# A change to a kernel

A Trainium2 kernel in Tile. Each change is traced through the code before it is run; then its result is given, and at the end why.

## The reference

~~~python
import numpy as np
import jax
import jax.numpy as jnp
def _softmax(x, axis=-1):
    return jax.nn.softmax(x, axis=axis)
def _gelu(x):
    return jax.nn.gelu(x, approximate=True)
def _silu(x):
    return jax.nn.silu(x)
def _sigmoid(x):
    return jax.nn.sigmoid(x)
def _layernorm(x, axis=-1, eps=1e-05):
    m = jnp.mean(x, axis=axis, keepdims=True)
    v = jnp.var(x, axis=axis, keepdims=True)
    return (x - m) / jnp.sqrt(v + eps)
def _scatter_add(tgt, idx, src, axis=0):
    return tgt.at[idx].add(src)
def _segment_sum(src, seg, n):
    return jax.ops.segment_sum(src, seg, n)
kernel_name = 'mk_cond_resid_d1_seqx_r2_4806c4'
def setup_inputs(seed: int=0):
    np.random.seed(seed)
    _w = jnp.asarray
    def _rec_inputs():
        import jax
        import jax.numpy as jnp
        _rk = jax.random.key(seed)
        x = 0.000341 + 1 * jax.random.normal(jax.random.fold_in(_rk, 1), (4, 1024, 512), jnp.float32)
        _lenS = 1024 - jax.random.randint(jax.random.fold_in(_rk, 7), (4,), 0, max(1, 1024 // 4) + 1, jnp.int32)
        _lenS2 = 1024 - jax.random.randint(jax.random.fold_in(_rk, 8), (4,), 0, max(1, 1024 // 4) + 1, jnp.int32)
        cond_512 = -0.003599 + 1.01223 * jax.random.normal(jax.random.fold_in(_rk, 11), (4, 256), jnp.float32)
        return (x, cond_512)
    x, cond_512 = _rec_inputs()
    def _L0_cond_setup():
        import jax, jax.numpy as jnp
        import numpy as np
        B, L, D = (8, 1024, 512)
        key = jax.random.key(seed)
        k0, k1, k2, k3 = jax.random.split(key, 4)
        hidden0 = jax.random.normal(k0, (B, D // 2), dtype=jnp.float32)
        hidden1 = jax.random.normal(k1, (B, D // 2), dtype=jnp.float32)
        x = jax.random.normal(k2, (B, L, D), dtype=jnp.float32)
        W = jax.random.normal(k3, (3 * D, D), dtype=jnp.float32) * (1.0 / np.sqrt(3 * D))
        b = jnp.zeros((D,), dtype=jnp.float32)
        return {'hidden0': hidden0, 'hidden1': hidden1, 'x': x, 'W': W, 'b': b}
    _L0_cond_all = _L0_cond_setup()
    _L0_cond_in = {k: v for k, v in _L0_cond_all.items() if k in ('W', 'b')}
    del _L0_cond_all
    return {'x': x, 'cond_512': cond_512, 'L0_cond_W': _L0_cond_in['W'], 'L0_cond_b': _L0_cond_in['b']}
def reference(x, cond_512, L0_cond_W, L0_cond_b):
    import jax
    import jax.numpy as jnp
    def _L0_cond_ref(hidden0, hidden1, x, W, b):
        import jax, jax.numpy as jnp
        import numpy as np
        B, L, D = (8, 1024, 512)
        hidden = jnp.concatenate([hidden0, hidden1], axis=-1)
        x_mean = jnp.mean(x, axis=1, keepdims=True)
        ones_L = jnp.ones((1, L, 1), dtype=x.dtype)
        fused = jnp.concatenate([x, x_mean * ones_L, hidden[:, None, :] * ones_L], axis=-1)
        relation = jax.nn.relu(jnp.einsum('bld,do->blo', fused, W) + b)
        return relation
    x = x + _L0_cond_ref(cond_512, cond_512, x, L0_cond_W, L0_cond_b)
    return x
_drawn_inputs = setup_inputs
def setup_inputs(seed=0):
    import zlib
    import numpy as np
    out = dict(_drawn_inputs(seed))
    spreads = {'L0_cond_b': (0.0, 0.1)}
    factors = {}
    for name, (base, spread) in spreads.items():
        noise = np.random.default_rng([zlib.crc32(name.encode()), seed]).standard_normal(out[name].shape)
        drawn = base * np.exp(spread * noise) if base else spread * noise
        out[name] = jnp.asarray(drawn.astype(out[name].dtype))
    for name, factor in factors.items():
        out[name] = (out[name] * factor).astype(out[name].dtype)
    return out
~~~

## The kernel

This version passes the check below.

~~~python
from contextlib import ExitStack
import concourse.bass as bass
import concourse.tile as tile
from concourse import mybir
from concourse.masks import make_identity
from concourse._compat import with_exitstack
F32 = mybir.dt.float32
F32R = mybir.dt.float32r
BF16 = mybir.dt.bfloat16
AF = mybir.ActivationFunctionType
ALU = mybir.AluOpType
AX = mybir.AxisListType
PSUM = bass.MemoryType.PSUM
N_WARM = 11
@with_exitstack
def kernel_body(
    ctx: ExitStack,
    tc: tile.TileContext,
    x: bass.AP,
    cond: bass.AP,
    W: bass.AP,
    b: bass.AP,
    out: bass.AP,
):
    nc = tc.nc
    B, L, D = x.shape
    H = cond.shape[1]
    P = 128
    Q = 32
    NQ = P // Q
    J = D // P
    KH = H // P
    T = 512
    NB = T // Q
    GR = L // T
    NG = B * GR
    HT = T // 2
    HB = NB // 2
    NZ = 6
    LEAD = 11
    const = ctx.enter_context(tc.tile_pool(name="const", bufs=1))
    zpool = ctx.enter_context(tc.tile_pool(name="zpool", bufs=NZ))
    spool = ctx.enter_context(tc.tile_pool(name="spool", bufs=J + LEAD))
    small = ctx.enter_context(tc.tile_pool(name="small", bufs=2))
    rpool = ctx.enter_context(tc.tile_pool(name="rpool", bufs=4))
    opool = ctx.enter_context(tc.tile_pool(name="opool", bufs=2))
    ps_o = ctx.enter_context(tc.tile_pool(name="ps_o", bufs=6, space=PSUM))
    ps_x = ctx.enter_context(tc.tile_pool(name="ps_x", bufs=2, space=PSUM))
    ctx.enter_context(tc.manual_schedule())
    xv = x.rearrange("r (g n t) (i d) -> (r g) i t n d", t=Q, n=NB, i=NQ)
    ov = out.rearrange("r (g n t) (i d) -> (r g) i t n d", t=Q, n=NB, i=NQ)
    Wv = W.rearrange("(s i j a) o -> s i a j o", i=NQ, j=J, a=Q)
    def quarter(i):
        return slice(i * Q, (i + 1) * Q)
    ident = const.tile([P, P], F32, name="ident")
    make_identity(nc, ident)
    zs = {}
    def load_x(g, n0=0, n1=NB, engines=(nc.sync,) * 4):
        if g not in zs:
            zs[g] = zpool.tile([P, NB, P], F32, tag="z", name=f"z{g}")
        for i in range(NQ):
            engines[i].dma_start(out=zs[g][quarter(i), n0:n1], in_=xv[g, i, :, n0:n1])
    def load_w(w, s, j0=0, j1=J, engines=(nc.sync,) * 4):
        for i in range(NQ):
            engines[i].dma_start(out=w[quarter(i), j0:j1], in_=Wv[s, i, :, j0:j1])
    both = (nc.sync, nc.sync, nc.scalar, nc.scalar)
    w_x = const.tile([P, J, D], F32, name="w_x")
    w_mean = const.tile([P, J, D], F32, name="w_mean")
    load_x(0, 0, HB, both)
    load_w(w_x, 0, 0, J // 2, both)
    load_w(w_x, 0, J // 2, J)
    c_sb = const.tile([B, H], F32, name="c_sb")
    nc.gpsimd.dma_start(out=c_sb, in_=cond)
    bT = const.tile([P, J], F32, name="bT")
    for i in range(NQ):
        nc.gpsimd.dma_start(
            out=bT[quarter(i)], in_=b.rearrange("(i j a) -> i a j", i=NQ, j=J)[i]
        )
    load_x(0, HB, NB)
    load_x(1)
    load_w(w_mean, 1)
    w_cond = const.tile([P, 2, KH * D], F32, name="w_cond")
    nc.sync.dma_start(
        out=w_cond.rearrange("p s (h o) -> p s h o", h=KH),
        in_=W[2 * D : 3 * D].rearrange("(s h p) o -> p s h o", p=P, h=KH),
    )
    for g in range(2, NZ):
        load_x(g)
    warm = const.tile([P, T], BF16, name="warm")
    nc.vector.memset(warm, 0.0)
    ones = const.tile([P, 1], F32, name="ones")
    nc.vector.memset(ones, 1.0)
    table_warm = const.tile([P, 1], F32, name="table_warm")
    nc.scalar.activation(table_warm, ones, AF.Relu)
    pw = ps_x.tile([P, T], F32, tag="aux", name="pw")
    pt = pw[:, : KH * B].rearrange("p (h b) -> p h b", h=KH)
    cT = const.tile([P, KH, B], F32, name="cT")
    def warm_up(n):
        for _ in range(n):
            nc.tensor.matmul(
                pw[:, KH * B :], lhsT=warm[:, :P], rhs=warm[:, KH * B :], start=True, stop=True
            )
    warm_up(N_WARM - 4)
    for h in range(KH):
        nc.tensor.matmul(
            pt[:, h, :], lhsT=c_sb[:, h * P : (h + 1) * P], rhs=ident[:B, :B],
            start=True, stop=True,
        )
    warm_up(4)
    quarters = const.tile([P, NQ, Q], F32, name="quarters")
    w_hi = const.tile([P, J, D], F32R, name="w_hi")
    w_lo = const.tile([P, J, D], F32R, name="w_lo")
    def given(t):
        return t.rearrange("p (i c a) -> p c i a", i=NQ, c=J)
    def reordered(t):
        return t.rearrange("p (c i a) -> p c i a", c=J, i=NQ)
    def split_w_hi(eng, j):
        out_, in_ = reordered(w_hi[:, j, :]), given(w_x[:, j, :])
        if eng is nc.scalar:
            eng.activation(out_, in_, AF.Copy)
        else:
            eng.tensor_copy(out_, in_)
    def split_w_lo(eng, j):
        eng.tensor_tensor(
            reordered(w_lo[:, j, :]),
            given(w_x[:, j, :]),
            reordered(w_hi[:, j, :].bitcast(F32)),
            ALU.subtract,
        )
    xT, hi, lo = {}, {}, {}
    NS = GR + 1
    sums = const.tile([P, B, J, NS], F32, name="sums")
    nc.gpsimd.memset(sums, 0.0)
    def prep_tiles(g):
        hi[g], lo[g] = [], []
    def turn(g, j, t0=0, t1=T):
        if not t0:
            if g > 1:
                xT[g, j] = ps_x.tile([P, T], F32, tag="aux", name=f"xT{g}_{j}")
            elif not j:
                first = opool.tile([P, J, T], F32, tag="o", name=f"xT{g}")
                for k in range(J):
                    xT[g, k] = first[:, k, :]
            hi[g].append(spool.tile([P, T], F32R, tag="hi", name=f"hi{g}_{j}"))
            lo[g].append(spool.tile([P, T], F32R, tag="lo", name=f"lo{g}_{j}"))
        nc.vector.transpose(
            xT[g, j][:, t0:t1].rearrange("p (n t) -> p n t", t=Q),
            zs[g][:, t0 // Q : t1 // Q, j * Q : (j + 1) * Q],
        )
    def split_hi(g, j, t0=0, t1=T):
        r, s = divmod(g, GR)
        if t0:
            s = NS - 1
        nc.scalar.activation(
            hi[g][j][:, t0:t1], xT[g, j][:, t0:t1], AF.Copy,
            accum_out=sums[:, r, j, s : s + 1],
        )
    def split_lo(g, j, t0=0, t1=T):
        nc.vector.tensor_tensor(
            lo[g][j][:, t0:t1], xT[g, j][:, t0:t1], hi[g][j][:, t0:t1].bitcast(F32),
            ALU.subtract,
        )
    wc = const.tile([P, KH * D], F32, name="wc")
    parts, totals = {}, {}
    def cond_weights(eng):
        eng.tensor_tensor(wc, w_cond[:, 0, :], w_cond[:, 1, :], ALU.add)
    def weigh_cond(r):
        terms = parts[r]
        for k in range(KH):
            nc.scalar.activation(
                terms[:, J + k, :], wc[:, k * D : (k + 1) * D], AF.Copy,
                scale=cT[:, k, r : r + 1],
            )
    def total(r):
        tot = small.tile([P, J], F32, tag="tot", name=f"tot{r}")
        nc.vector.tensor_reduce(tot, sums[:, r], AX.X, ALU.add)
        nc.vector.tensor_scalar(tot, tot, 1.0 / L, None, ALU.mult)
        totals[r] = tot
    def weigh_mean(r):
        parts[r] = small.tile([P, J + KH, D], F32, tag="terms", bufs=1, name=f"terms{r}")
        for j in range(J):
            nc.scalar.activation(
                parts[r][:, j, :], w_mean[:, j, :], AF.Copy, scale=totals[r][:, j : j + 1]
            )
    def add_up(r, eng):
        t = parts[r]
        eng.tensor_tensor(t[:, 0:2, :], t[:, 0:2, :], t[:, 2:4, :], ALU.add)
        eng.tensor_tensor(t[:, 0, :], t[:, 0, :], t[:, 1, :], ALU.add)
        for k in range(KH):
            eng.tensor_tensor(t[:, 0, :], t[:, 0, :], t[:, J + k, :], ALU.add)
    def add_partitions(r):
        terms = parts[r]
        turned = terms[:, 1, :]
        nc.vector.transpose(turned, terms[:, 0, :])
        s = small.tile([P, D // Q], F32, tag="s", name=f"s{r}")
        nc.vector.tensor_reduce(s, turned.rearrange("p (k a) -> p k a", a=Q), AX.X, ALU.add)
        parts[r] = s
    biases = {}
    def bias_term(r):
        pb = ps_x.tile([P, NQ, J], F32, tag="aux", name=f"pb{r}")
        nc.tensor.matmul(
            pb.rearrange("p i c -> p (i c)"), lhsT=quarters.rearrange("p i a -> p (i a)"),
            rhs=parts.pop(r), start=True, stop=True,
        )
        t = small.tile([P, J], F32, tag="bias", name=f"bias{r}")
        for i in range(NQ):
            q = quarter(i)
            nc.vector.tensor_tensor(t[q], pb[q, i, :], bT[q], ALU.add)
        biases[r] = t
    def bank(g, c):
        return ps_o.tile([P, T], F32, tag="po", name=f"po{g}_{c}")
    def passes(g):
        return ((w_hi, hi[g]), (w_lo, hi[g]), (w_hi, lo[g]))
    def product(po, g, c, t0=0, t1=T):
        n = 0
        for w, v in passes(g):
            for j in range(J):
                nc.tensor.matmul(
                    po[:, t0:t1], lhsT=w[:, j, c * P : (c + 1) * P], rhs=v[j][:, t0:t1],
                    start=(n == 0), stop=(n == 3 * J - 1),
                )
                n += 1
    def product_in_order(pos, order, t0, t1):
        for n, (w, v, j) in enumerate(order):
            for c in range(J):
                nc.tensor.matmul(
                    pos[c][:, t0:t1], lhsT=w[:, j, c * P : (c + 1) * P], rhs=v[j][:, t0:t1],
                    start=(n == 0), stop=(n == len(order) - 1),
                )
    outs, ys = {}, {}
    def keep(g, c, po):
        y = rpool.tile([P, T], F32, tag="kept", name=f"kept{g}_{c}")
        nc.scalar.activation(y, po, AF.Copy)
        return y
    def relu(g, c, po, t0=0, t1=T):
        y = rpool.tile([P, T], F32, tag="y", name=f"y{g}_{c}_{t0}")
        nc.scalar.activation(
            y[:, t0:t1], po[:, t0:t1], AF.Relu, bias=biases[g // GR][:, c : c + 1]
        )
        ys[g, c, t0] = y
    def turn_back(g, c, t0=0, t1=T):
        if g not in outs:
            outs[g] = opool.tile([P, NB, P], F32, tag="o", name=f"o{g}")
        nc.vector.transpose(
            outs[g][:, t0 // Q : t1 // Q, c * Q : (c + 1) * Q],
            ys.pop((g, c, t0))[:, t0:t1].rearrange("p (n t) -> p n t", t=Q),
        )
    def add_x(eng, g, n0, n1, c=None):
        d = slice(0, P) if c is None else slice(c * Q, (c + 1) * Q)
        o = outs[g][:, n0:n1, d]
        eng.tensor_tensor(o, o, zs[g][:, n0:n1, d], ALU.add)
    def store(g, n0=0, n1=NB, engines=(nc.sync,) * 4):
        for i in range(NQ):
            engines[i].dma_start(out=ov[g, i, :, n0:n1], in_=outs[g][quarter(i), n0:n1])
    prep_tiles(0)
    prep_tiles(1)
    for j in range(J):
        turn(0, j, 0, HT)
        split_hi(0, j, 0, HT)
    split_w_hi(nc.vector, 0)
    split_w_hi(nc.scalar, 1)
    split_lo(0, 0, 0, HT)
    split_lo(0, 1, 0, HT)
    split_w_hi(nc.vector, 3)
    split_w_hi(nc.scalar, 2)
    split_lo(0, 2, 0, HT)
    split_lo(0, 3, 0, HT)
    for j in range(J):
        split_w_lo(nc.vector if j < J // 2 else nc.gpsimd, j)
    for j in range(J):
        turn(0, j, HT, T)
        split_hi(0, j, HT, T)
    for j in range(J):
        split_lo(0, j, HT, T)
    nc.vector.tensor_copy(cT, pt)
    pos = [bank(0, c) for c in range(J)]
    product_in_order(
        pos,
        [(w_hi, hi[0], 0), (w_hi, hi[0], 1), (w_hi, lo[0], 0), (w_hi, lo[0], 1)]
        + [(w_hi, hi[0], 3), (w_hi, hi[0], 2), (w_hi, lo[0], 3), (w_hi, lo[0], 2)]
        + [(w_lo, hi[0], j) for j in range(J)],
        0, HT,
    )
    for j in range(J):
        turn(1, j)
        split_hi(1, j)
    split_lo(1, 0)
    total(0)
    for j in range(1, J):
        split_lo(1, j)
    delta = small.tile([P, Q], F32, tag="delta", bufs=1, name="delta")
    nc.vector.tensor_reduce(
        delta, ident.rearrange("p (i a) -> p a i", i=NQ), AX.X, ALU.add
    )
    nc.vector.tensor_copy(quarters, delta.unsqueeze(1).to_broadcast([P, NQ, Q]))
    product_in_order(pos, [(w, v, j) for w, v in passes(0) for j in range(J)], HT, T)
    cond_weights(nc.vector)
    weigh_mean(0)
    kept = [keep(0, c, pos[c]) for c in range(J)]
    weigh_cond(0)
    add_up(0, nc.gpsimd)
    waiting = [(0, c, kept[c]) for c in range(J)]
    in_sbuf = {(0, c) for c in range(J)}
    ready, turned = [], []
    todo = [(g, j) for g in range(2, NG) for j in range(J)]
    at = {2 * J - 1: [lambda: add_partitions(0), lambda: bias_term(0)]}
    def split_turned(step):
        while turned:
            g, j = turned.pop(0)
            split_lo(g, j)
            if g % GR == GR - 1:
                r = g // GR
                if j == J - 1:
                    total(r)
                    weigh_mean(r)
                    weigh_cond(r)
                    add_up(r, nc.gpsimd)
                    at[step + 5] = [lambda: add_partitions(r), lambda: bias_term(r)]
    def turn_back_ready():
        while ready:
            g, c = ready.pop(0)
            turn_back(g, c)
            if c == J - 1:
                add_x(nc.gpsimd, g, 0, HB)
                add_x(nc.gpsimd, g, HB, NB)
                store(g)
                if g + NZ < NG:
                    load_x(g + NZ)
    for g in range(1, NG - 1):
        for c in range(J):
            step = g * J + c
            po = bank(g, c)
            product(po, g, c)
            fresh = []
            while waiting and waiting[0][0] // GR in biases and len(fresh) < 2:
                g1, c1, po1 = waiting.pop(0)
                relu(g1, c1, po1)
                fresh.append((g1, c1))
            new = 0
            while todo and new < 2 and todo[0][0] * J + todo[0][1] <= step + LEAD:
                g1, c1 = todo.pop(0)
                if c1 == 0:
                    prep_tiles(g1)
                turn(g1, c1)
                split_hi(g1, c1)
                split_turned(step)
                turned.append((g1, c1))
                new += 1
            if not new:
                split_turned(step)
            if step in at:
                split_turned(step)
            for f in at.pop(step, []):
                f()
            turn_back_ready()
            ready += fresh
            held = [n for n, (g1, c1, po1) in enumerate(waiting) if not (g1, c1) in in_sbuf]
            if len(held) > 4:
                g1, c1, po1 = waiting[held[0]]
                waiting[held[0]] = (g1, c1, keep(g1, c1, po1))
                in_sbuf.add((g1, c1))
            waiting.append((g, c, po))
    g = NG - 1
    for t0 in (0, HT):
        n0, n1 = t0 // Q, (t0 + HT) // Q
        for c in range(J):
            po = bank(g, c)
            product(po, g, c, t0, t0 + HT)
            turn_back_ready()
            for f in at.pop(g * J + c, []) if not t0 else []:
                f()
            while waiting:
                g1, c1, po1 = waiting.pop(0)
                relu(g1, c1, po1)
                turn_back_ready()
                ready.append((g1, c1))
            turn_back_ready()
            relu(g, c, po, t0, t0 + HT)
            turn_back(g, c, t0, t0 + HT)
            add_x(nc.vector if t0 and c == J - 1 else nc.gpsimd, g, n0, n1, c)
        store(g, n0, n1, (nc.sync, nc.sync, nc.sync, nc.gpsimd) if t0 else (nc.sync,) * 4)
_INS = ["x", "cond_512", "L0_cond_W", "L0_cond_b"]
_OUTS = [((4, 1024, 512), "float32")]
def kernel(**inputs):
    import numpy as _np
    import concourse.bacc as _bacc
    import concourse.tile as _tile
    from concourse import mybir as _mybir
    from concourse.bass_utils import run_bass_kernel_spmd as _run
    nc = _bacc.Bacc("TRN2", target_bir_lowering=False, num_devices=1)
    arrays, args = {}, []
    for name in _INS:
        a = _np.ascontiguousarray(inputs[name])
        arrays[f"in_{name}_dram"] = a
        args.append(nc.dram_tensor(f"in_{name}_dram", a.shape, _mybir.dt.from_np(a.dtype), kind="ExternalInput").ap())
    for i, (shape, dtype) in enumerate(_OUTS):
        dt = _mybir.dt.from_np(_np.dtype(dtype))
        args.append(nc.dram_tensor(f"out_{i}_dram", shape, dt, kind="ExternalOutput").ap())
    with _tile.TileContext(nc) as tc:
        kernel_body(tc, *args)
    r = _run(nc, [arrays], core_ids=[0])
    return r.results[0]["out_0_dram"]
~~~

## The check

Each version is built for the chip and then run in the instruction-level simulator with its race detector on. The run must end, and the outputs must be finite and agree with the reference within bounds. A version can fail by a data race, a semaphore race, a deadlock, NaN or inf, wrong values, a read of memory that it has not written, or a refusal by the build. The simulator fills memory that was never written with NaN and refuses most reads of bytes that still belong to an earlier tile. Tile gives a tile its slot at its first write; tiles of one tag take their slots in the order in which the code first writes them, while other ready work may be reordered; a deadlock over slots is found when the kernel is built. The race detector takes semaphore waits and drains, with what follows from them, as order. Queue order serves between TensorE's matmuls and transposes, except in the row-tile case below; on another engine it does not order a compute instruction's write after an earlier compute instruction's read, whatever the distance. It also counts as data races, when nothing orders them, two engines on one PSUM bank and 32-partition quadrant, reads included; two matmuls from different row tiles of one tiling mode into one bank and quadrant; and two Pool instructions in which different Q7 cores both read or both write the same 16 partitions, the cores being counted from each operand's start partition. A wait on an engine's compute instruction covers its earlier compute instructions. Most reads of SBUF or PSUM bytes last written under another tensor's name are refused, padding included.

## Change 1, to the kernel above

~~~diff
--- before.py
+++ after.py
@@ -39,11 +39,12 @@
     NZ = 6
     LEAD = 11
     const = ctx.enter_context(tc.tile_pool(name="const", bufs=1))
+    wpool = ctx.enter_context(tc.tile_pool(name="wpool", bufs=1))
     zpool = ctx.enter_context(tc.tile_pool(name="zpool", bufs=NZ))
-    spool = ctx.enter_context(tc.tile_pool(name="spool", bufs=J + LEAD))
+    spool = ctx.enter_context(tc.tile_pool(name="spool", bufs=J + LEAD + 2))
     small = ctx.enter_context(tc.tile_pool(name="small", bufs=2))
     rpool = ctx.enter_context(tc.tile_pool(name="rpool", bufs=4))
-    opool = ctx.enter_context(tc.tile_pool(name="opool", bufs=2))
+    opool = ctx.enter_context(tc.tile_pool(name="opool", bufs=3))
     ps_o = ctx.enter_context(tc.tile_pool(name="ps_o", bufs=6, space=PSUM))
     ps_x = ctx.enter_context(tc.tile_pool(name="ps_x", bufs=2, space=PSUM))
     ctx.enter_context(tc.manual_schedule())
@@ -64,7 +65,7 @@
         for i in range(NQ):
             engines[i].dma_start(out=w[quarter(i), j0:j1], in_=Wv[s, i, :, j0:j1])
     both = (nc.sync, nc.sync, nc.scalar, nc.scalar)
-    w_x = const.tile([P, J, D], F32, name="w_x")
+    w_x = wpool.tile([P, J, D], F32, tag="w", name="w_x")
     w_mean = const.tile([P, J, D], F32, name="w_mean")
     load_x(0, 0, HB, both)
     load_w(w_x, 0, 0, J // 2, both)
@@ -79,13 +80,6 @@
     load_x(0, HB, NB)
     load_x(1)
     load_w(w_mean, 1)
-    w_cond = const.tile([P, 2, KH * D], F32, name="w_cond")
-    nc.sync.dma_start(
-        out=w_cond.rearrange("p s (h o) -> p s h o", h=KH),
-        in_=W[2 * D : 3 * D].rearrange("(s h p) o -> p s h o", p=P, h=KH),
-    )
-    for g in range(2, NZ):
-        load_x(g)
     warm = const.tile([P, T], BF16, name="warm")
     nc.vector.memset(warm, 0.0)
     ones = const.tile([P, 1], F32, name="ones")
@@ -165,7 +159,8 @@
     def cond_weights(eng):
         eng.tensor_tensor(wc, w_cond[:, 0, :], w_cond[:, 1, :], ALU.add)
     def weigh_cond(r):
-        terms = parts[r]
+        terms = small.tile([P, J + KH, D], F32, tag="terms", bufs=1, name=f"terms{r}")
+        parts[r] = terms
         for k in range(KH):
             nc.scalar.activation(
                 terms[:, J + k, :], wc[:, k * D : (k + 1) * D], AF.Copy,
@@ -176,9 +171,8 @@
         nc.vector.tensor_reduce(tot, sums[:, r], AX.X, ALU.add)
         nc.vector.tensor_scalar(tot, tot, 1.0 / L, None, ALU.mult)
         totals[r] = tot
-    def weigh_mean(r):
-        parts[r] = small.tile([P, J + KH, D], F32, tag="terms", bufs=1, name=f"terms{r}")
-        for j in range(J):
+    def weigh_mean(r, j0=0, j1=J):
+        for j in range(j0, j1):
             nc.scalar.activation(
                 parts[r][:, j, :], w_mean[:, j, :], AF.Copy, scale=totals[r][:, j : j + 1]
             )
@@ -228,10 +222,6 @@
                     start=(n == 0), stop=(n == len(order) - 1),
                 )
     outs, ys = {}, {}
-    def keep(g, c, po):
-        y = rpool.tile([P, T], F32, tag="kept", name=f"kept{g}_{c}")
-        nc.scalar.activation(y, po, AF.Copy)
-        return y
     def relu(g, c, po, t0=0, t1=T):
         y = rpool.tile([P, T], F32, tag="y", name=f"y{g}_{c}_{t0}")
         nc.scalar.activation(
@@ -267,6 +257,13 @@
     split_lo(0, 3, 0, HT)
     for j in range(J):
         split_w_lo(nc.vector if j < J // 2 else nc.gpsimd, j)
+    w_cond = wpool.tile([P, 2, KH * D], F32, tag="w", name="w_cond")
+    nc.sync.dma_start(
+        out=w_cond.rearrange("p s (h o) -> p s h o", h=KH),
+        in_=W[2 * D : 3 * D].rearrange("(s h p) o -> p s h o", p=P, h=KH),
+    )
+    for g in range(2, NZ):
+        load_x(g)
     for j in range(J):
         turn(0, j, HT, T)
         split_hi(0, j, HT, T)
@@ -295,15 +292,16 @@
     nc.vector.tensor_copy(quarters, delta.unsqueeze(1).to_broadcast([P, NQ, Q]))
     product_in_order(pos, [(w, v, j) for w, v in passes(0) for j in range(J)], HT, T)
     cond_weights(nc.vector)
+    kept = opool.tile([P, J, T], F32, tag="o", name="kept")
+    for c in range(J):
+        nc.scalar.activation(kept[:, c, :], pos[c], AF.Copy)
+    weigh_cond(0)
     weigh_mean(0)
-    kept = [keep(0, c, pos[c]) for c in range(J)]
-    weigh_cond(0)
     add_up(0, nc.gpsimd)
-    waiting = [(0, c, kept[c]) for c in range(J)]
-    in_sbuf = {(0, c) for c in range(J)}
+    waiting = [(0, c, kept[:, c, :]) for c in range(J)]
     ready, turned = [], []
     todo = [(g, j) for g in range(2, NG) for j in range(J)]
-    at = {2 * J - 1: [lambda: add_partitions(0), lambda: bias_term(0)]}
+    at = {2 * J - 2: [lambda: add_partitions(0)], 2 * J - 1: [lambda: bias_term(0)]}
     def split_turned(step):
         while turned:
             g, j = turned.pop(0)
@@ -311,17 +309,19 @@
             if g % GR == GR - 1:
                 r = g // GR
                 if j == J - 1:
+                    weigh_cond(r)
                     total(r)
-                    weigh_mean(r)
-                    weigh_cond(r)
-                    add_up(r, nc.gpsimd)
-                    at[step + 5] = [lambda: add_partitions(r), lambda: bias_term(r)]
+                    weigh_mean(r, 0, J // 2)
+                    at[step + 1] = [
+                        lambda: weigh_mean(r, J // 2, J), lambda: add_up(r, nc.gpsimd)
+                    ]
+                    at[step + 4] = [lambda: add_partitions(r), lambda: bias_term(r)]
     def turn_back_ready():
         while ready:
             g, c = ready.pop(0)
             turn_back(g, c)
             if c == J - 1:
-                add_x(nc.gpsimd, g, 0, HB)
+                add_x(nc.gpsimd if g % GR else nc.vector, g, 0, HB)
                 add_x(nc.gpsimd, g, HB, NB)
                 store(g)
                 if g + NZ < NG:
@@ -354,11 +354,6 @@
                 f()
             turn_back_ready()
             ready += fresh
-            held = [n for n, (g1, c1, po1) in enumerate(waiting) if not (g1, c1) in in_sbuf]
-            if len(held) > 4:
-                g1, c1, po1 = waiting[held[0]]
-                waiting[held[0]] = (g1, c1, keep(g1, c1, po1))
-                in_sbuf.add((g1, c1))
             waiting.append((g, c, po))
     g = NG - 1
     for t0 in (0, HT):
~~~

### Trace

1. The hunks in order.
- Pools: new `wpool` (bufs 1), `spool` 15 to 17 slots per tag, `opool` 2 to 3.
- `w_x` moves to `wpool`, tag "w".
- The `w_cond` load and `load_x(2..5)` leave the prologue.
- `weigh_cond` now creates `terms{r}`; `weigh_mean` takes a j range.
- `keep` goes.
- `w_cond` reappears under tag "w" after the `split_w_lo` loop, followed by `load_x(2..5)`.
- `kept` becomes one `opool` tile, tag "o"; `weigh_cond(0)` precedes `weigh_mean(0)`.
- `at` starts as {6: add_partitions, 7: bias_term}.
- `split_turned` defers half of the mean weighing and `add_up` to step+1, and the partition sum and bias to step+4.
- The first half of `add_x` goes to VectorE for even g.
- The `held` block, which evacuated PSUM banks, goes.

2. Space. B=4, L=1024, D=512, H=256, so J=4, KH=2, NB=16, GR=2, NG=8. Per partition, `const` loses `w_x` and `w_cond` (16384 bytes) and `wpool` adds 8192. `spool` adds 2 tags × 2 × 2048 = 8192. `rpool` loses tag "kept", 4 × 2048 = 8192. `opool` adds 8192. The net is zero, so the total equals that of the version that fits.

3. Does `w_cond` overwrite `w_x` too early? The readers of `w_x` are `split_w_hi` (VectorE j 0 and 3, ScalarE j 1 and 2) and `split_w_lo` (VectorE j 0 and 1, Pool j 2 and 3). All precede the new DMA in the code, and none reads `w_x` later. With bufs 1, the slot for `w_cond` comes only after the release of `w_x`, which depends on every accessor on three engines. Both tiles are 8192 bytes, and the DMA covers all [P, 2, 1024] elements before `cond_weights` reads them.

4. Can that wait on the sync queue make a cycle? Behind it sit `load_x(2..5)`. The splits need only `w_x`, `z0`, and earlier work, whose loads are ahead on the queue or on ScalarE's. Pool's part needs `w_hi` and its earlier memset and identity. `cond_weights(nc.vector)` waits for `w_cond`, but VectorE's `split_w_lo` is ahead of it. `z2` to `z5` are first read at step 4 and later. No edge runs backwards.

5. Closures: `cond_weights` names `w_cond`, bound later in `kernel_body` but before the call. No call to `keep` and no use of `in_sbuf` survives. `kept[:, c, :]` is [P, T], and `relu` slices it as it did a tile.

6. Slots of tag "o". First writes come as xT0, xT1, kept, o0, o1, o2, and so on. The first three take three slots. o0, first written by `turn_back(0, 0)` at step 9, needs one of them: xT0 was last read by `split_lo(0, j, HT, T)` and xT1 by `split_lo(1, 3)`, both long before. o1 takes the other. o2 starts at step 13, after `relu(0, 3)` at step 9 has read `kept`. o3 uses a stored slot. Every slice of `kept` is written by an activation from a fully produced bank.

7. `todo` by hand: steps 4 to 7 turn tiles 8–9, 10–11, 12–13, 14–15; steps 8, 9 and 10 turn 16–17, 18–19, 20–21; then one tile (step+11) per step until 31 at step 20. Step 6 is now in `at`, so tile 13 is flushed there. At step 7 the flush before the pops reaches (3, 3), so r=1 starts: `at[8]`, `at[11]`.

8. `terms`, bufs 1. terms0 is last used by `add_partitions(0)`, popped at step 6. terms1 is first written by `weigh_cond(1)` at step 7, so its release already stands earlier in the code. Step 8 weighs j 2 and 3 and then issues `add_up(1)`: planes 0–3 come from the two mean calls and 4–5 from `weigh_cond`, so all are written first. Step 11 sums partitions and makes bias 1. For r=2, (5, 3) is turned at step 12 and split at 13, giving `at[14]` and `at[17]`. For r=3, (7, 3) is turned at 20 and split at 21, giving `at[22]` and `at[25]`. No key collides, and 25 is inside the loop's last step, 27. Each lambda holds the `r` of its own `split_turned` call, where at most one group end occurs.

9. `ps_x` has two slots. A step flushes the older turned tile before the second turn, and `if step in at` flushes again before `pb`. The new keys 6, 8, 14 and 22 only flush earlier. There is never a third live "aux" tile ahead of its release.

10. PSUM banks without `held`: are six enough? The four banks of group 0 are freed by the `kept` copies. Steps 4–7 hold po1_0..3, four live. Step 8 takes a fifth and step 9 a sixth, while `relu` there drains only group 0 from SBUF. Step 10 writes po2_2 with all six live, and the first release, `relu(1, 0)`, stands after `product` in the code. This is a suspected deadlock.

11. Follow the wait. TensorE stops at po2_2. `relu(1, 0)` needs po1_0 (finished at step 4), bias 0 and a "y" slot. `bias_term(0)`'s matmul was issued at step 7, ahead of the blocked product on TensorE. The "y" slots of (0, 0) and (0, 1) are freed by `turn_back` at step 9, whose o0 slot is free by step 6 above. ScalarE work ahead (`split_hi` for tiles 18 and 19, `weigh_mean(1, 2, 4)`) needs VectorE turns, loaded z4, and hi slots of tiles whose products are already issued; none needs po2_2. So ScalarE reaches `relu(1, 0)` and TensorE resumes.

12. Would the builder accept a release that comes later in the code? Before the change, step 7's flush ran `weigh_mean(1)` ahead of `add_partitions(0)` in code, with `terms` at bufs 1. There a first write waited on a later-coded read on another engine, and the build accepted it; ready work on other engines goes on. This is the same form, without a cycle.

13. Other bank counts: step 10 ends with five live, step 11 takes a sixth and relus two, and bias 1 follows. Step 12 has five, then the count falls. Around steps 17 and 25 two or three are live. The last loop starts nearly empty. A reused bank waits for ScalarE's release, so TensorE and ScalarE do not meet in it.

14. `add_x` on VectorE for even g covers n 0–7 while Pool covers n 8–15 of the same tile: the bytes are disjoint. All operands lie in SBUF and start at partition 0, so the Trainium skill's different-quadrant hang for VectorE does not apply. `store` and `load_x(g + NZ)` depend on both halves.

15. Weighing: the arithmetic is unchanged, since each plane is still written before `add_up`, and the mean still uses complete `sums`. The riskiest new access is the seventh bank at step 10, closed by `relu(g1, c1, po1)` for (1, 0), which depends on nothing behind the blocked product. The forecast is a pass, with the remaining risk a slot deadlock at build.

Verdict before the run: it passes the check (chance of passing: 88 in 100).

### Result

The version passed the check.

## Why change 1 passed

A near version deadlocked:

~~~text
DeadlockException: Deadlock detected!
Tile terms2_608 (needed by I-609, InstActivation from kernel.py::165) is waiting for a slot of tag 'terms' of pool 'small' (bufs=1); all of that tag's slots are held by terms1_434.
If the tiles on a line above must be live at the same time, raise bufs= for their tag or give some of them another tag.
  line 395, in kernel: with _tile.TileContext(nc) as tc:
~~~

From that version to this one:

~~~diff
--- before.py
+++ after.py
@@ -309,7 +309,6 @@
             if g % GR == GR - 1:
                 r = g // GR
-                if j == 1:
+                if j == J - 1:
                     weigh_cond(r)
-                elif j == J - 1:
                     total(r)
                     weigh_mean(r, 0, J // 2)
@@ -317,5 +316,5 @@
                         lambda: weigh_mean(r, J // 2, J), lambda: add_up(r, nc.gpsimd)
                     ]
-                    at[step + 5] = [lambda: add_partitions(r), lambda: bias_term(r)]
+                    at[step + 4] = [lambda: add_partitions(r), lambda: bias_term(r)]
     def turn_back_ready():
         while ready:
~~~

The riskiest place is tag "terms", with `bufs=1`. In `weigh_cond(r)`, ScalarE takes the slot. VectorE's `add_partitions` is the last reader that frees it.

In the passing version the test `j == J - 1` starts r=1 at step 7, so `at[step + 4]` puts `add_partitions(1)` at step 11. Tile (5,3) is turned at step 12 and split at step 13, where `weigh_cond(2)` follows. The release comes first.

The near version called `weigh_cond` at `j == 1`. Tile (5,1) is split at step 11, so terms2 is wanted there, while `at[step + 5]` puts `add_partitions(1)` at step 12. Its message says terms2 waits on the slot held by terms1.

The cycle, likely since the message names the two tiles and the waiting activation but not the queues, is this. At step 12, `split_hi` of (5,3) queues on ScalarE behind the blocked `weigh_cond(2)`. The flush under `if step in at` queues that tile's `split_lo` on VectorE before `add_partitions(1)`, and `split_lo` needs `split_hi`.

The rule, from the message and the code, is that under `manual_schedule` a slot wait must not stand in its engine's queue ahead of work that its release needs. Either edit alone is not run.

On a chip. No chip run of this version is shown, and a pass in the simulator leaves that open.

The trace in hindsight. The forecast was right. Step 8 decided it: terms1 starts at step 7 after its slot's last use at step 6, with sums at 11, 17 and 25. A recount gives terms2 at step 13 and terms3 at step 21, after the releases at steps 11 and 17. Step 9's list of new keys leaves out 11 and 25, which changes nothing. Step 12 rested partly on the earlier version having been accepted. The pass settles the doubt of steps 10 to 12 about the seventh bank at build; the near version shows that a release coded later can be fatal, likely because there it closes a cycle.

To carry over. When a change moves the first write of a one-slot tile or its last read, list by hand, for each later round, the step of both, and check that nothing queued before the releasing read waits on work queued behind the new write.
